# A change to a kernel

A Trainium2 kernel in raw Bass. Each change is traced through the code before it is run; then its result is given, and at the end why.

## The inputs

From the reference program:

~~~python
kernel_name = 'mk_adj_resnorm_d2_adj_r2_095f83'
~~~

The reference program's inputs, by name, type and shape:

~~~text
x: float32 [32, 256, 128]
adj: float32 [256, 256]
L0_gnn_W1: float32 [128, 128]
L0_gnn_b1: float32 [128]
L0_gnn_W2: float32 [128, 128]
L0_gnn_b2: float32 [128]
L1_gnn_Wg0: float32 [128, 128]
L1_gnn_bg0: float32 [128]
L1_gnn_Wg1: float32 [128, 128]
L1_gnn_bg1: float32 [128]
L1_gnn_Wih: float32 [4, 512, 128]
L1_gnn_Whh: float32 [4, 512, 128]
L1_gnn_bih: float32 [4, 512]
L1_gnn_bhh: float32 [4, 512]
~~~

## The kernel

This version passes the check below. Parts that the changes do not touch are left out, as marked.

~~~python
from contextlib import ExitStack
import concourse.bass as bass
from concourse import mybir
ALU = mybir.AluOpType
ACT = mybir.ActivationFunctionType
F32 = mybir.dt.float32
AX_X = mybir.AxisListType.X
P = 128
T = 2
N = T * P
LN_EPS = 1e-5
TINY = 1e-30
POINTS = 7
ROUNDS = 6
BIG = 1e38
FLOOR = 1e-37
DEFLATE = 8.0 * 2.0 ** -24
class Chain:
    def __init__(self, engine, sem, base=0):
        self.engine, self.sem, self.base, self.n = engine, sem, base, 0
    def post(self, ins):
        self.n += 1
        ins.then_inc(self.sem, 1)
    def wait(self, n):
        self.engine.wait_ge(self.sem, self.base + n)
    def __call__(self, ins):
        self.n += 1
        ins.then_inc(self.sem, 1)
        self.engine.wait_ge(self.sem, self.base + self.n)
def spectral_lstm_kernel(nc, x, adj, W1, b1, W2, b2, Wg0, bg0, Wg1, bg1, Wih, Whh, bih, bhh, out):
    B = x.shape[0]
    with ExitStack() as ctx:
        def sb(name, shape, dt=F32):
            return ctx.enter_context(nc.sbuf_tensor(name, shape, dt))
        def sem(name):
            return ctx.enter_context(nc.semaphore(name))
        banks = [ctx.enter_context(nc.psum_tensor(f"bank{i}", [P, 512], F32)) for i in range(8)]
        GR = 4
        H = P // 2
# ... lines 40 to 44 left out
        A = sb("A", [P, T, N + 1])
        I_vec = sb("I_vec", [P, T, N + 1])
        I_ = I_vec[:, :, 0:N]
# ... lines 48 to 52 left out
        QT = sb("QT", [P, T, N])
# ... lines 54 to 56 left out
        U = sb("U", [P, T, N])
        UT = sb("UT", [P, T, N])
        S = sb("S", [P, T, N])
# ... lines 60 to 70 left out
        NB = sb("NB", [P, N])
        junk = sb("junk", [P, T, N])
        Aa = sb("Aa", [P, T])
        VP = [sb(f"VP{i}", [P, 4, T]) for i in range(2)]
# ... lines 75 to 84 left out
        F = GR * POINTS
        GRID = H * F
# ... lines 87 to 112 left out
        Z = sb("Z", [P, T, N])
        ZT = sb("ZT", [P, T, N])
# ... lines 115 to 124 left out
        D = P
        C = B // 8
        CHUNKS = B // C
        CW = C * D
        xs = sb("xs", [P, T, B * D])
        G = sb("G", [P, T, B * D])
# ... lines 131 to 140 left out
        WT = [sb("WihT", [P, 16, P]), sb("WhhT", [P, 16, P])]
# ... lines 142 to 152 left out
        MV = sb("MV", [P, T, B, 2])
# ... lines 154 to 157 left out
        def tiles(flat):
            return flat.rearrange("p (t n) -> p t n", t=T)
        def sequences(flat):
            return flat.rearrange("p (c n) -> p c n", c=C)
# ... lines 162 to 178 left out
        JOBS = []
# ... lines 180 to 187 left out
        NJ = len(JOBS)
        GATES = [3 if s_ == 0 else 4 for _, s_, _, _, _ in JOBS]
        NG = sum(GATES)
        PAIRS = CHUNKS // 2
        def jobs_before(i, k, s):
            return i * 2 * NJ + 2 * k + s
        def acts_before(i, k, s):
            return i * 2 * NG + 2 * sum(GATES[:k]) + s * GATES[k]
        def prods_before(i, k, s):
            later = [2 if step else 0 for _, step, _, _, _ in JOBS]
            return i * 2 * sum(later) + 2 * sum(later[:k]) + s * later[k]
        def shaped(flat, shape):
            n = 1
            for k in shape:
                n *= k
            return flat[:, 0:n] if len(shape) == 1 else flat[:, 0:n].rearrange("p (c w) -> p c w", c=shape[0])
# ... lines 204 to 230 left out
        p_ready = sem("p_ready")
# ... lines 232 to 245 left out
        v_kept = sem("v_kept")
        cols_ready = sem("cols_ready")
        (lead_ready, sign_ready, signed_ready, nb_ready, h_ready, rh_ready, minus_ready, k_ready, g_ready,
         s2_ready, half_done) = [
# ... lines 250 to 274 left out
        PHASES = [(k, k + N // 8, k) for k in range(0, N, N // 8)]
        def qtmp_before(j, t0):
            return j * 2 if t0 == 0 else j + P
        MS_FIRST = 2 * (P - 1) + 10
        MS_LINKS = MS_FIRST + 3
        QC = P // 4
        def pivots_done(i):
            return 2 + 2 * i
        W_LOADS = 8
        CONSTS = 8 + POINTS
# ... lines 285 to 309 left out
        def _(pool):
# ... lines 311 to 343 left out
            for j0, j1, c0 in PHASES:
                t0 = c0 // P
                with pool.Fori(j0, j1) as j:
                    for t in range(t0, T):
                        pool.wait_ge(qtmp_ready, 1 + qtmp_before(j, t0) + t - t0 + 1)
                        nc.gpsimd.tensor_tensor(QT[:, t, :], QT[:, t, :], qtmp[:, t, :],
                                                ALU.add).then_inc(QT_done, 1)
# ... lines 351 to 372 left out
        def _(act):
# ... lines 374 to 383 left out
            for j0, j1, c0 in PHASES:
                t0 = c0 // P
                with act.Fori(j0 // 2, j1 // 2) as half_j:
                    for odd in range(2):
# ... lines 388 to 392 left out
                        for src, dst in ((A, col_A), (I_vec, col_I), (below, col_below)):
                            ins = nc.scalar.activation(dst[:, t0:T], src[:, t0:T, bass.ds(j + 1, 1)].squeeze(2),
                                                       ACT.Copy)
                        ins.then_inc(cols_ready, 1)
                        act.wait_ge(nrv_ready, n)
                        act.wait_ge(qrow_ready, act.snap(half_j * 2 + (odd + 2)))
                        act.wait_ge(QT_done, qtmp_before(j, t0) + 1)
                        for t in range(t0, T):
                            nc.scalar.activation(qtmp[:, t, :], banks[5][:, 0:N], ACT.Copy,
                                                 scale=parts_of[1 - odd][:, 0, t:t + 1]).then_inc(qtmp_ready, 1)
# ... lines 403 to 468 left out
        def _(pe):
# ... lines 470 to 483 left out
            for k in range(8):
# ... lines 485 to 490 left out
                ins.then_inc(wT_ready, 1)
            def over_rows(out_ap, lhs, rhs, t0):
                for t in range(t0, T):
                    ins = nc.tensor.matmul(out_ap, lhs(t), rhs(t), start=(t == t0), stop=(t == T - 1))
                return ins
            pe.wait_ge(deg_ready, 1)
# ... lines 497 to 503 left out
            for j0, j1, c0 in PHASES:
                t0, w = c0 // P, N - c0
                with pe.Fori(j0 // 2, j1 // 2) as half_j:
                    for odd in range(2):
# ... lines 508 to 510 left out
                        over_rows(banks[odd][:, 0:w + 1], lambda t: I_vec[:, t, N:N + 1].to_broadcast([P, P]),
                                  lambda t: I_vec[:, t, c0:N + 1], t0).then_inc(arow_ready, 1)
                        pe.wait_ge(v_kept, n)
                        pe.wait_ge(QT_done, qtmp_before(j, t0) + 1)
                        over_rows(banks[5][:, 0:N], lambda t: VP[1 - odd][:, 0, t:t + 1].to_broadcast([P, P]),
                                  lambda t: QT[:, t, :], t0).then_inc(qrow_ready, 1)
                        pe.wait_ge(p_ready, n)
                        over_rows(banks[2][:, 0:w + 1], lambda t: VP[odd][:, 1, t:t + 1].to_broadcast([P, P]),
                                  lambda t: I_vec[:, t, c0:N + 1], t0).then_inc(prow_ready, 1)
            pe.wait_ge(diag_ready, 1)
            for t in range(T):
# ... lines 522 to 525 left out
            with pe.Fori(0, CHUNKS) as c:
                for t in range(T):
                    pe.wait_ge(xst_ready, c * T + t + 1)
                    for b in range(C):
                        ins = nc.tensor.transpose(banks[1 + t][:, b * P:(b + 1) * P], xst[:, t, b * P:(b + 1) * P],
                                                  ident[:])
                    ins.then_inc(xT_ready, 1)
                for t in range(T):
                    pe.wait_ge(xT_saved, c * T + t + 1)
                    if t == 0:
                        pe.wait_ge(G_saved, 1 + c * T)
                    for b in range(C):
                        ins = nc.tensor.matmul(banks[3 + t][:, b * P:(b + 1) * P], xT[:, t, b * P:(b + 1) * P],
                                               W1s[:], start=True, stop=True)
                    ins.then_inc(G_ready, 1)
            pe.wait_ge(G_saved, 1 + CHUNKS * T)
            def search_products(n):
                pe.wait_ge(last_ready, n)
                nc.tensor.matmul(banks[6][:, 0:F], swap[:], last[:], start=True, stop=True).then_inc(partner_ready, 1)
                pe.wait_ge(count_ready, n)
                nc.tensor.matmul(banks[7][:, 0:F], pair[:], cnt[:], start=True, stop=True).then_inc(total_ready, 1)
            search_products(1)
            pe.wait_ge(spread_ready, 1)
            for k in range(4):
                nc.tensor.matmul(banks[k][:, 0:GRID // 4], ones[:],
                                 spread_cnt[:, k * (H // 4):(k + 1) * (H // 4), :].rearrange("p h f -> p (h f)"),
                                 start=True, stop=True).then_inc(allcnt_ready, 1)
            with pe.Fori(0, ROUNDS - 1) as r:
                search_products(pe.snap(r + 2))
            pe.wait_ge(q_ready, 1)
            for k in range(2):
                nc.tensor.matmul(banks[6 + k][:, :], swap[:], q4[:, k * 512:(k + 1) * 512], start=True,
                                 stop=True).then_inc(qswap_ready, 1)
            pe.wait_ge(amax_ready, 2)
            nc.tensor.matmul(banks[0][:, 0:2], ones[:], pv[:, 0:2], start=True, stop=True).then_inc(alam_ready, 1)
            pe.wait_ge(Z_ready, T)
            for t in range(T):
                for s in range(T):
                    ins = nc.tensor.transpose(banks[t][:, s * P:(s + 1) * P], Z[:, s, t * P:(t + 1) * P], ident[:])
                ins.then_inc(ZT_ready, 1)
            pe.wait_ge(ZT_saved, 2)
            def square(bank, lhsT, rhs):
                for m in range(T):
                    for k in range(T):
                        ins = nc.tensor.matmul(banks[bank][:, m * N:(m + 1) * N], lhsT[:, k, m * P:(m + 1) * P],
                                               rhs[:, k, :], start=(k == 0), stop=(k == T - 1))
                return ins
            square(2, QT, ZT).then_inc(Uraw_ready, 1)
            square(3, ZT, QT).then_inc(Uraw_ready, 1)
            pe.wait_ge(Uraw_saved, 2)
            square(4, U, U).then_inc(gram_ready, 1)
            pe.wait_ge(gram_saved, 1)
            square(5, UT, Xp).then_inc(U_ready, 1)
            square(6, Xp, UT).then_inc(U_ready, 1)
            pe.wait_ge(U_saved, 2)
            with pe.Fori(0, PAIRS) as i:
                pe.wait_ge(aggb_ready, 1 + i * (2 * T))
                for s in range(2):
                    for m in range(T):
                        for k in range(T):
                            ins = nc.tensor.matmul(banks[4 * s + m][:, :], U[:, k, m * P:(m + 1) * P],
                                                   G[:, k, bass.ds(i * (2 * CW) + s * CW, CW)], start=(k == 0),
                                                   stop=(k == T - 1))
                        ins.then_inc(agg_ready, 1)
                pe.wait_ge(y_used, 1 + i * (2 * T))
                for s in range(2):
                    pe.wait_ge(relu_ready, (i * 2 + s + 1) * T)
                    for b in range(C):
                        o = banks[4 * s + 2 + b // 2][:, b % 2 * N:(b % 2 + 1) * N]
                        for k in range(T):
                            ins = nc.tensor.matmul(o, rls[s][:, k, b * P:(b + 1) * P], UT[:, k, :], start=(k == 0),
                                                   stop=(k == T - 1))
                        if b % 2:
                            ins.then_inc(ur_ready, 1)
                for s in range(2):
                    pe.wait_ge(ur_saved, (i * 2 + s + 1) * T)
                    for t in range(T):
                        for b in range(C):
                            ins = nc.tensor.matmul(banks[4 * s + 2 + t][:, b * P:(b + 1) * P],
                                                   urTs[s][:, b, t * P:(t + 1) * P], W2s[:], start=True, stop=True)
                        ins.then_inc(y_ready, 1)
            def gate_products(k, s, which, rhs, start, stop):
                wd, step, _, _, shape = JOBS[k]
                for g_ in (0, 2, 1, 3):
                    if g_ == 1 and step == 0:
                        continue
                    ins = nc.tensor.matmul(shaped(banks[4 * s + g_][:, :], shape),
                                           WT[which][:, 4 * (wd - 1) + g_, :], rhs, start=start, stop=stop)
                return ins
            def times_adj(src, s, done):
                for b in range(C):
                    o = banks[4 * s + 2 + b // 2][:, b % 2 * N:(b % 2 + 1) * N]
                    for k in range(T):
                        ins = nc.tensor.matmul(o, src[:, k, b * P:(b + 1) * P], adjT[:, k, :], start=(k == 0),
                                               stop=(k == T - 1))
                    if b % 2:
                        ins.then_inc(done, 1)
            with pe.Fori(0, PAIRS) as i:
                for s in range(2):
                    pe.wait_ge(x1s_ready, (i * 2 + s + 1) * T)
                    times_adj(x1c[s], s, ax_ready)
                for s in range(2):
                    pe.wait_ge(ax_saved, (i * 2 + s + 1) * T)
                    pe.wait_ge(x2_ready, 1 + i * (2 * T))
                    for t in range(T):
                        for b in range(C):
                            ins = nc.tensor.matmul(banks[4 * s + t][:, b * P:(b + 1) * P],
                                                   axT[s][:, b, t * P:(t + 1) * P], Wg0s[:], start=True, stop=True)
                        ins.then_inc(h1_ready, 1)
                for s in range(2):
                    pe.wait_ge(h1_saved, (i * 2 + s + 1) * T)
                    times_adj(h1[s], s, ah_ready)
                for s in range(2):
                    pe.wait_ge(ah_saved, (i * 2 + s + 1) * T)
                    for t in range(T):
                        nc.tensor.matmul(banks[4 * s + t][:, :], Wg1s[:],
                                         ahT[s][:, 2 * t:2 * t + 2, :].rearrange("p c n -> p (c n)"),
                                         start=True, stop=True).then_inc(h2_ready, 1)
                for k, (wd, step, seq, _, shape) in enumerate(JOBS):
                    for s in range(2):
                        if k == 0:
                            pe.wait_ge(h2_saved, (i * 2 + s + 1) * T)
                        else:
                            pe.wait_ge(act_done, acts_before(i, k - 1, s) + GATES[k - 1])
                        if k >= 2 and step == 0:
                            pe.wait_ge(hid_ready, jobs_before(i, k - 1, s) + 1)
                        ins = gate_products(k, s, 0, seq(hc[s]), True, step == 0)
                        if step > 0:
                            pe.wait_ge(hid_ready, jobs_before(i, k - 1, s) + 1)
                            ins = gate_products(k, s, 1, shaped(hid[s], shape), False, True)
                        ins.then_inc(gates_ready, 1)
                for s in range(2):
                    pe.wait_ge(hid_ready, jobs_before(i, NJ - 1, s) + 1)
                    for t in range(T):
                        for b in range(C):
                            ins = nc.tensor.transpose(banks[4 * s + t][:, b * P:(b + 1) * P],
                                                      hc[s][:, b, t * P:(t + 1) * P], ident[:])
                        ins.then_inc(hT_ready, 1)
        @block.vector
        def _(dve):
            V = nc.vector
            link = Chain(dve, dve_link)
            dve.wait_ge(consts, CONSTS)
            dve.wait_ge(loaded_adj, 16)
            for t in range(T):
                dve.wait_ge(adjT_ready, t + 1)
                V.tensor_copy(adjT[:, t, :], banks[t][:, 0:N]).then_inc(adjT_saved, 1)
            dve.wait_ge(adjT_saved, T)
            link(V.tensor_tensor(S[:], adj_sb[:], adjT[:], ALU.add))
            V.tensor_scalar(S[:], S[:], 0.5, None, ALU.mult).then_inc(S_ready, 1)
            dve.wait_ge(S_ready, 1)
            V.tensor_tensor(msk[:], S[:], I_, ALU.mult).then_inc(S_ready, 1)
            dve.wait_ge(colsum_ready, 1)
            link(V.tensor_copy(rowD[:], banks[3][:, 0:N]))
            link(V.scalar_tensor_tensor(out=rowA[:], in0=banks[2][:, 0:N], scalar=2.0, in1=rowD[:],
                                        op0=ALU.mult, op1=ALU.subtract))
            V.tensor_scalar(rowB[:], rowA[:], TINY, None, ALU.max).then_inc(deg_ready, 1)
            dve.wait_ge(gw_loaded, 64)
            V.tensor_tensor(bstage[:, 0, :], bstage[:, 0, :], bstage[:, 1, :], ALU.add).then_inc(bias_ready, 1)
            dve.wait_ge(degroot_ready, 1)
            link(V.reciprocal(rowD[:], rowC[:]))
            link(V.tensor_tensor(rowD[:], rowD[:], rowB[:], ALU.mult))
            link(V.tensor_tensor(rowC[:], rowC[:], rowD[:], ALU.add))
            link(V.tensor_scalar(rowC[:], rowC[:], 0.5, None, ALU.mult))
            link(V.reciprocal(rowD[:], rowC[:]))
            link(V.tensor_scalar(rowB[:], rowA[:], 0.0, None, ALU.is_gt))
            link(V.tensor_tensor(rowD[:], rowD[:], rowB[:], ALU.mult))
            for t in range(T):
                link(V.tensor_tensor(wk[:, t, :], I_[:, t, :], rowD[:], ALU.mult))
                link(V.tensor_reduce(dinv_col[:, t:t + 1], wk[:, t, :], AX_X, ALU.add))
                link(V.tensor_tensor(wk[:, t, :], I_[:, t, :], rowA[:], ALU.mult))
                link(V.tensor_tensor(wk[:, t, :], wk[:, t, :], S[:, t, :], ALU.subtract))
                link(V.scalar_tensor_tensor(out=A[:, t, 0:N], in0=wk[:, t, :], scalar=dinv_col[:, t:t + 1],
                                            in1=rowD[:], op0=ALU.mult, op1=ALU.mult))
            link(V.tensor_reduce(sm[:, 0:1], below[:, 0, 0:N], AX_X, ALU.add))
            link(V.tensor_scalar(sm[:, 1:2], lower_half[:], -1.0, float(H), ALU.add, ALU.mult))
            for g in range(GR):
                link(V.tensor_scalar(eigidx[:, g:g + 1], sm[:, 0:1], sm[:, 1:2], float(g * H), ALU.add, ALU.add))
            link(V.memset(A[:, :, N:N + 1], 0.0))
            V.tensor_tensor(vec_col, A[:, :, 0], below[:, :, 0], ALU.mult).then_inc(a_ready, 1)
            for j0, j1, c0 in PHASES:
                t0, w = c0 // P, N - c0
                ts = slice(t0, T)
                with dve.Fori(j0 // 2, j1 // 2) as half_j:
                    for odd in range(2):
                        j = half_j * 2 + odd
                        n, n1 = dve.snap(j + 1), dve.snap(j + 2)
                        arow = banks[odd]
                        prow = banks[2]
                        lead = bass.ds(j + 1 - c0, 1)
                        parts, vp = parts_of[odd], VP[odd]
                        a_lead, nb, v_lead = leads[:, 0:1], leads[:, 1:2], leads[:, 2:3]
                        dve.wait_ge(arow_ready, n)
                        V.tensor_scalar(sigma, arow[:, w:w + 1], TINY, None, ALU.max).then_inc(sigma_ready, 1)
                        V.tensor_scalar(a_lead, arow[:, lead], 1.0, None, ALU.mult).then_inc(lead_ready, 1)
                        dve.wait_ge(A_done, n)
                        def times_column(t):
                            V.tensor_tensor_reduce(out=junk[:, t, 0:w], in0=A[:, t, c0:N], in1=arow[:, 0:w],
                                                   scale=1.0, scalar=0.0, op0=ALU.mult, op1=ALU.add,
                                                   accum_out=Aa[:, t:t + 1])
                        times_column(t0)
                        dve.wait_ge(qrow_ready, n)
                        dve.wait_ge(qtmp_ready, 1 + qtmp_before(j, t0))
                        dve.wait_ge(lead_ready, n)
                        V.tensor_scalar(sgh[:], a_lead, 0.0, -0.5, ALU.is_ge, ALU.add).then_inc(sign_ready, 1)
                        dve.wait_ge(root_ready, n)
                        V.reciprocal(sm[:, 0:1], root)
                        dve.wait_ge(sign_ready, n)
                        V.tensor_tensor(signed_sr[:], sr[:], sgh[:].to_broadcast([P, 2]), ALU.mult).then_inc(signed_ready, 1)
                        if t0 == 0:
                            times_column(1)
                        dve.wait_ge(cols_ready, n)
                        dve.wait_ge(signed_ready, n)
                        V.scalar_tensor_tensor(out=nb, in0=sm[:, 0:1], scalar=signed_sr[:, 0:1],
                                               in1=signed_sr[:, 1:2], op0=ALU.mult, op1=ALU.add).then_inc(nb_ready, 1)
                        V.tensor_scalar(minus_flag[:], sigma, TINY, -1.0, ALU.is_gt, ALU.mult)
                        dve.wait_ge(nb_ready, n)
                        V.scalar_tensor_tensor(out=vec_col[:, ts], in0=col_I[:, ts], scalar=nb, in1=vec_col[:, ts],
                                               op0=ALU.mult, op1=ALU.add).then_inc(v_ready, 1)
                        V.scalar_tensor_tensor(out=vp[:, 1, ts], in0=col_A[:, ts], scalar=nb, in1=Aa[:, ts],
                                               op0=ALU.mult, op1=ALU.add).then_inc(p_ready, 1)
                        V.scalar_tensor_tensor(out=sm[:, 2:3], in0=a_lead, scalar=nb, in1=sigma,
                                               op0=ALU.mult, op1=ALU.add).then_inc(h_ready, 1)
                        dve.wait_ge(v_ready, n)
                        V.tensor_scalar(vp[:, 0, ts], vec_col[:, ts], 1.0, None, ALU.mult).then_inc(v_kept, 1)
                        dve.wait_ge(h_ready, n)
                        V.reciprocal(sm[:, 3:4], sm[:, 2:3]).then_inc(rh_ready, 1)
                        V.tensor_tensor(v_lead, a_lead, nb, ALU.add)
                        dve.wait_ge(v_kept, n1)
                        V.tensor_tensor(vp[:, 2:4, ts], vp[:, 0:2, ts],
                                        col_below[:, ts].unsqueeze(1).to_broadcast([P, 2, T - t0]), ALU.mult)
                        dve.wait_ge(rh_ready, n)
                        V.tensor_tensor(sm[:, 4:5], sm[:, 3:4], minus_flag[:], ALU.mult).then_inc(minus_ready, 1)
                        V.tensor_tensor(base_col[:, ts], col_A[:, ts], col_below[:, ts], ALU.mult)
                        minus_rh = sm[:, 4:5]
                        dve.wait_ge(minus_ready, n)
                        V.tensor_tensor(sm[:, 6:7], v_lead, minus_rh, ALU.mult)
                        V.tensor_tensor(parts[:, :, ts], vp[:, :, ts], minus_rh.unsqueeze(2).to_broadcast([P, 4, T - t0]),
                                        ALU.mult).then_inc(nrv_ready, 1)
                        dve.wait_ge(nrv_ready, n1)
                        V.scalar_tensor_tensor(out=base_col[:, ts], in0=parts[:, 3, ts], scalar=v_lead,
                                               in1=base_col[:, ts], op0=ALU.mult, op1=ALU.add)
                        V.tensor_scalar(arow[:, lead], v_lead, 1.0, None, ALU.mult)
                        dve.wait_ge(prow_ready, n)
                        V.tensor_scalar(sm[:, 7:8], prow[:, w:w + 1], sm[:, 6:7], prow[:, lead], ALU.mult,
                                        ALU.add).then_inc(k_ready, 1)
                        V.tensor_tensor(sm[:, 5:6], prow[:, w:w + 1], minus_rh, ALU.mult).then_inc(g_ready, 1)
                        dve.wait_ge(k_ready, n)
                        V.scalar_tensor_tensor(out=vec_col[:, ts], in0=parts[:, 2, ts], scalar=sm[:, 7:8],
                                               in1=base_col[:, ts], op0=ALU.mult, op1=ALU.add).then_inc(a_ready, 1)
                        for t in range(t0, T):
                            ins = V.scalar_tensor_tensor(out=A[:, t, c0:N], in0=prow[:, 0:w],
                                                         scalar=parts[:, 0, t:t + 1], in1=A[:, t, c0:N],
                                                         op0=ALU.mult, op1=ALU.add)
                            if t == t0:
                                dve.wait_ge(g_ready, n)
                                V.scalar_tensor_tensor(out=s2[:, ts], in0=parts[:, 0, ts], scalar=sm[:, 5:6],
                                                       in1=parts[:, 1, ts], op0=ALU.mult,
                                                       op1=ALU.add).then_inc(s2_ready, 1)
                        ins.then_inc(half_done, 1)
                        V.tensor_scalar(NB[:, bass.ds(j, 1)], nb, 1.0, None, ALU.mult)
                        dve.wait_ge(s2_ready, n)
                        for t in range(t0, T):
                            if t > t0:
                                dve.wait_ge(half_done, n)
                            ins = V.scalar_tensor_tensor(out=A[:, t, c0:N], in0=arow[:, 0:w],
                                                         scalar=s2[:, t:t + 1], in1=A[:, t, c0:N],
                                                         op0=ALU.mult, op1=ALU.add)
                        ins.then_inc(A_done, 1)
            dve.wait_ge(A_done, 1 + N)
            V.tensor_tensor(msk[:], A[:, :, 0:N], I_, ALU.mult).then_inc(diag_ready, 1)
            link(V.memset(NB[:, N - 1:N], 0.0))
            link(V.memset(e2s[:, 0:1], 0.0))
            link(V.tensor_tensor(e2s[:, 1:N], NB[:, 0:N - 1], NB[:, 0:N - 1], ALU.mult))
            link(V.tensor_scalar(e2s[:], e2s[:], FLOOR, -1.0, ALU.max, ALU.mult))
            link(V.tensor_scalar(e_row[:], NB[:], -1.0, None, ALU.mult))
            dve.wait_ge(drow_ready, 1)
            dve.wait_ge(wT_saved, 8)
            link(V.tensor_copy(d_row[:], banks[0][:, 0:N]))
            link(V.tensor_tensor(rowB[:], e_row[:], NB[:], ALU.max))
            link(V.tensor_reduce(sm[:, 0:1], d_row[:], AX_X, ALU.max))
            link(V.tensor_reduce(sm[:, 1:2], rowB[:], AX_X, ALU.max))
            link(V.tensor_reduce(sm[:, 2:3], d_row[:], AX_X, ALU.min))
            link(V.tensor_scalar(sm[:, 3:4], sm[:, 1:2], 2.002, sm[:, 0:1], ALU.mult, ALU.add))
            link(V.tensor_scalar(sm[:, 4:5], sm[:, 1:2], -2.002, sm[:, 2:3], ALU.mult, ALU.add))
            link(V.tensor_tensor(width[:], sm[:, 3:4], sm[:, 4:5], ALU.subtract))
            link(V.tensor_tensor(sm[:, 5:6], width[:], sm[:, 3:4], ALU.max))
            link(V.tensor_scalar(sm[:, 6:7], sm[:, 4:5], -1.0, None, ALU.mult))
            link(V.tensor_tensor(sm[:, 5:6], sm[:, 5:6], sm[:, 6:7], ALU.max))
            link(V.scalar_tensor_tensor(out=sm[:, 4:5], in0=sm[:, 5:6], scalar=-1e-5, in1=sm[:, 4:5],
                                        op0=ALU.mult, op1=ALU.add))
            link(V.scalar_tensor_tensor(out=width[:], in0=sm[:, 5:6], scalar=2e-5, in1=width[:],
                                        op0=ALU.mult, op1=ALU.add))
            for g in range(GR):
                link(V.tensor_scalar(lo[:, g:g + 1], sm[:, 4:5], 1.0, None, ALU.mult))
            link(V.tensor_tensor_scan(out=steps_row[:], data0=ones[:, 0:F], data1=ones[:, 0:F], initial=0.0,
                                      op0=ALU.add, op1=ALU.bypass))
            link(V.tensor_scalar(sm[:, 0:1], eigidx[:, 0:1], float(F), None, ALU.mult))
            link(V.tensor_scalar(steps_row[:], steps_row[:], sm[:, 0:1], 1.0 / (GRID + 1), ALU.add, ALU.mult))
            link(V.memset(dd[:, 0:1], 0.0))
            link(V.memset(e2d[:, 0:1], 0.0))
            link(V.tensor_copy(dd[0:H, :], d_row[0:H, :]))
            link(V.tensor_copy(dd[H:P, :], d_row[H:P, ::-1]))
            link(V.tensor_copy(e2d[0:H, 1:N], e2s[0:H, 1:N]))
            link(V.tensor_copy(e2d[H:P, 1:N], e2s[H:P, N - 1:0:-1]))
            V.tensor_scalar(pts[:], steps_row[:], width[:, 0:1], lo[:, 0:1], ALU.mult, ALU.add).then_inc(pts_ready, 1)
            def pivots(chain, steps, shifted, pivot, width_, quarter=None):
                for i in range(1, steps):
                    if quarter and i % QC == 0:
                        quarter(i // QC)
                    chain(V.reciprocal(inv[:, 0:width_], pivot(i - 1)))
                    chain(V.scalar_tensor_tensor(out=pivot(i), in0=inv[:, 0:width_], scalar=e2d[:, i:i + 1],
                                                 in1=shifted(i), op0=ALU.mult, op1=ALU.add))
            def count_below(ms, n, cells):
                dve.wait_ge(pts_ready, n)
                ms(V.tensor_tensor(dx[:, 0:QC, :], dd[:, 0:QC].unsqueeze(2).to_broadcast([P, QC, F]),
                                   pts[:].unsqueeze(1).to_broadcast([P, QC, F]), ALU.subtract))
                ms(V.tensor_copy(q[:, 0, :], dx[:, 0, :]))
                pivots(ms, P, lambda i: dx[:, i, :], lambda i: q[:, i, :], F,
                       lambda c: dve.wait_ge(dx_ready, 3 * (n - 1) + c))
                V.tensor_scalar(last[:], q[:, P - 1, :], -BIG, BIG, ALU.max, ALU.min).then_inc(last_ready, 1)
                dve.wait_ge(last_ready, n)
                ms.post(V.tensor_scalar(q[:, 3 * QC:P, :], q[:, 3 * QC:P, :], 0.0, None, ALU.is_lt))
                ms.post(V.tensor_scalar(gneg[:], last[:], 0.0, None, ALU.is_lt))
                ms.wait(ms.n - 1)
                dve.wait_ge(negative_ready, n)
                ms(V.tensor_reduce(cnt[:], q[:, 2 * QC:P, :].rearrange("p n f -> p f n"), AX_X, ALU.add))
                dve.wait_ge(partner_ready, n)
                ms(V.reciprocal(inv[:], banks[6][:, 0:F]))
                ms(V.scalar_tensor_tensor(out=inv[:], in0=inv[:], scalar=e2s[:, P:P + 1], in1=last[:],
                                          op0=ALU.mult, op1=ALU.add))
                ms(V.tensor_scalar(inv[:], inv[:], 0.0, None, ALU.is_lt))
                ms(V.tensor_tensor(inv[:], inv[:], gneg[:], ALU.subtract))
                V.scalar_tensor_tensor(out=cnt[:], in0=inv[:], scalar=lower_half[:, 0:1], in1=cnt[:],
                                       op0=ALU.mult, op1=ALU.add).then_inc(count_ready, 1)
                ms(V.tensor_scalar(width[:], width[:], 1.0 / cells, None, ALU.mult))
                dve.wait_ge(total_ready, n)
            def step_up(ms):
                ms(V.scalar_tensor_tensor(out=lo[:], in0=moved[:], scalar=width[:, 0:1], in1=lo[:],
                                          op0=ALU.mult, op1=ALU.add))
            ms = Chain(dve, ms_link)
            count_below(ms, 1, GRID + 1)
            assert ms.n == MS_FIRST, ms.n
            V.tensor_tensor(spread_cnt[:], banks[7][:, 0:F].unsqueeze(1).to_broadcast([P, H, F]),
                            ident[:, 0:H].unsqueeze(2).to_broadcast([P, H, F]), ALU.mult).then_inc(spread_ready, 1)
            for k in range(4):
                dve.wait_ge(allcnt_ready, k + 1)
                for g in range(GR):
                    link(V.tensor_scalar(dx_flat[:, 0:GRID // 4], banks[k][:, 0:GRID // 4], eigidx[:, g:g + 1],
                                         0.0, ALU.is_le, ALU.add, accum_out=below_e[:, g, k:k + 1]))
            link(V.tensor_reduce(moved[:], below_e[:], AX_X, ALU.add))
            step_up(link)
            with dve.Fori(0, ROUNDS - 1) as r:
                ms = Chain(dve, ms_link, MS_FIRST + r * MS_LINKS)
                V.scalar_tensor_tensor(out=pts[:].rearrange("p (g f) -> p g f", g=GR),
                                       in0=frac[:].unsqueeze(1).to_broadcast([P, GR, POINTS]),
                                       scalar=width[:, 0:1], in1=lo[:].unsqueeze(2).to_broadcast([P, GR, POINTS]),
                                       op0=ALU.mult, op1=ALU.add).then_inc(pts_ready, 1)
                count_below(ms, dve.snap(r + 2), POINTS + 1)
                ms(V.tensor_tensor(inv[:].rearrange("p (g f) -> p g f", g=GR),
                                   banks[7][:, 0:F].rearrange("p (g f) -> p g f", g=GR),
                                   eigidx[:].unsqueeze(2).to_broadcast([P, GR, POINTS]), ALU.is_le))
                ms(V.tensor_reduce(moved[:], inv[:].rearrange("p (g f) -> p g f", g=GR), AX_X, ALU.add))
                step_up(ms)
                assert ms.n == MS_LINKS, ms.n
            link(V.tensor_scalar(width[:], width[:], 0.5, None, ALU.mult))
            link(V.tensor_scalar(lamg[:], lo[:], width[:, 0:1], None, ALU.add))
            link(V.tensor_copy(lam[0:H, :], lamg[0:H, 0:T]))
            link(V.tensor_copy(lam[H:P, :], lamg[H:P, T:GR]))
            V.tensor_tensor(pv[:, 0:1], lam[:, 0:1], I_[:, 0, 0:1], ALU.mult).then_inc(amax_ready, 1)
            V.tensor_tensor(pv[:, 1:2], lam[:, 1:2], I_[:, 1, N - 1:N], ALU.mult).then_inc(amax_ready, 1)
            link(V.tensor_tensor(dx4.rearrange("p (n g) -> p n g", g=GR), dd[:].unsqueeze(2).to_broadcast([P, N, GR]),
                                 lamg[:].unsqueeze(1).to_broadcast([P, N, GR]), ALU.subtract))
            link(V.tensor_copy(q4[:, 0:GR], dx4[:, 0:GR]))
            tw = Chain(dve, tw_link)
            pivots(tw, N, lambda i: dx4[:, i * GR:(i + 1) * GR], lambda i: q4[:, i * GR:(i + 1) * GR], GR)
            V.tensor_scalar(q4, q4, -BIG, BIG, ALU.max, ALU.min).then_inc(q_ready, 1)
            dve.wait_ge(q_ready, 1)
            own = q4.rearrange("p (n g) -> p g n", g=GR)
            tw(V.tensor_copy(top[0:H], own[0:H, 0:T, :]))
            tw(V.tensor_copy(bottom[H:P], own[H:P, T:GR, ::-1]))
            dve.wait_ge(qswap_ready, 2)
            for k in range(2):
                other = banks[6 + k][:, :].rearrange("p (n g) -> p g n", g=GR)
                tw(V.tensor_copy(bottom[0:H, :, N - (k + 1) * P:N - k * P], other[0:H, 0:T, ::-1]))
                tw(V.tensor_copy(top[H:P, :, k * P:(k + 1) * P], other[H:P, T:GR, :]))
            vec = Chain(dve, vec_link)
            for t in range(T):
                down, up = top[:, t, :], bottom[:, t, :]
                vec(V.tensor_tensor(gam[:, t, :], down, up, ALU.add))
                vec(V.tensor_scalar(wk[:, t, :], d_row[:], lam[:, t:t + 1], None, ALU.subtract))
                vec(V.tensor_tensor(gam[:, t, :], gam[:, t, :], wk[:, t, :], ALU.subtract))
                vec(V.scalar_tensor_tensor(out=gam[:, t, :], in0=gam[:, t, :], scalar=-1.0, in1=gam[:, t, :],
                                           op0=ALU.mult, op1=ALU.max))
                vec(V.tensor_reduce(moved[:, t:t + 1], gam[:, t, :], AX_X, ALU.min))
                vec(V.tensor_scalar(msk[:, t, :], gam[:, t, :], moved[:, t:t + 1], None, ALU.is_le))
                vec(V.tensor_tensor_scan(out=wk[:, t, :], data0=msk[:, t, :], data1=msk[:, t, :], initial=0.0,
                                         op0=ALU.add, op1=ALU.bypass))
                vec(V.tensor_scalar(wk[:, t, :], wk[:, t, :], 1.0, None, ALU.is_equal))
                vec(V.tensor_tensor(msk[:, t, :], msk[:, t, :], wk[:, t, :], ALU.mult))
                vec(V.reciprocal(rF[:, t, :], down))
                vec(V.tensor_tensor(rF[:, t, :], rF[:, t, :], NB[:], ALU.mult))
                vec(V.reciprocal(rB[:, t, :], up))
                vec(V.memset(rB[:, t, 0:1], 0.0))
                vec(V.tensor_tensor(rB[:, t, 1:N], rB[:, t, 1:N], NB[:, 0:N - 1], ALU.mult))
                for r_ in (rF, rB):
                    vec(V.tensor_scalar(r_[:, t, :], r_[:, t, :], -3e38, 3e38, ALU.max, ALU.min))
                vec(V.tensor_tensor_scan(out=wk[:, t, ::-1], data0=rF[:, t, ::-1], data1=msk[:, t, ::-1],
                                         initial=0.0, op0=ALU.mult, op1=ALU.add))
                vec(V.tensor_tensor_scan(out=Z[:, t, :], data0=rB[:, t, :], data1=msk[:, t, :],
                                         initial=0.0, op0=ALU.mult, op1=ALU.add))
                vec(V.tensor_tensor(Z[:, t, :], Z[:, t, :], wk[:, t, :], ALU.add))
                vec(V.tensor_tensor(Z[:, t, :], Z[:, t, :], msk[:, t, :], ALU.subtract))
                vec(V.tensor_tensor(wk[:, t, :], Z[:, t, :], Z[:, t, :], ALU.mult))
                ins = V.tensor_reduce(nsq[:, t:t + 1], wk[:, t, :], AX_X, ALU.add)
                if t < T - 1:
# ... lines 942 to 953 left out
            K = N // 16 - 1
# ... lines 955 to 962 left out
            def spread(row):
                return row.unsqueeze(1).to_broadcast([P, T, K])
            def every16(first):
                return slice(first, first + 16 * (K - 1) + 1, 16)
# ... lines 967 to 1048 left out
            def over_batches(tile):
                return tile.unsqueeze(1).to_broadcast([P, C, D])
            STATS = 2 * T * C + T + 1
# ... lines 1052 to 1138 left out
_INS = ['x', 'adj', 'L0_gnn_W1', 'L0_gnn_b1', 'L0_gnn_W2', 'L0_gnn_b2', 'L1_gnn_Wg0', 'L1_gnn_bg0', 'L1_gnn_Wg1',
        'L1_gnn_bg1', 'L1_gnn_Wih', 'L1_gnn_Whh', 'L1_gnn_bih', 'L1_gnn_bhh']
def kernel(**inputs):
# ... lines 1142 to 1147 left out
    for name in _INS:
        a = _np.ascontiguousarray(inputs[name])
        arrays[f"in_{name}_dram"] = a
        args.append(nc.dram_tensor(f"in_{name}_dram", a.shape, _mybir.dt.from_np(a.dtype), kind="ExternalInput").ap())
    args.append(nc.dram_tensor("out_0_dram", inputs['x'].shape, F32, kind="ExternalOutput").ap())
# ... lines 1153 to 1156 left out
~~~

## The check

Each version is built for the chip and then run in the instruction-level simulator with its race detector on. The run must end, and the outputs must be finite and agree with the reference within bounds. A version can fail by a data race, a semaphore race, a deadlock, NaN or inf, wrong values, a read of memory that it has not written, or a refusal by the build. The simulator fills memory that was never written with NaN and refuses most reads of bytes that still belong to an earlier tile.

## Change 1, to the kernel above

~~~diff
--- before.py
+++ after.py
@@ -723,7 +723,8 @@
                             V.tensor_tensor_reduce(out=junk[:, t, 0:w], in0=A[:, t, c0:N], in1=arow[:, 0:w],
                                                    scale=1.0, scalar=0.0, op0=ALU.mult, op1=ALU.add,
                                                    accum_out=Aa[:, t:t + 1])
-                        times_column(t0)
+                        if t0 == 0:
+                            times_column(0)
                         dve.wait_ge(qrow_ready, n)
                         dve.wait_ge(qtmp_ready, 1 + qtmp_before(j, t0))
                         dve.wait_ge(lead_ready, n)
@@ -734,10 +735,12 @@
                         V.tensor_tensor(signed_sr[:], sr[:], sgh[:].to_broadcast([P, 2]), ALU.mult).then_inc(signed_ready, 1)
                         if t0 == 0:
                             times_column(1)
-                        dve.wait_ge(cols_ready, n)
                         dve.wait_ge(signed_ready, n)
                         V.scalar_tensor_tensor(out=nb, in0=sm[:, 0:1], scalar=signed_sr[:, 0:1],
                                                in1=signed_sr[:, 1:2], op0=ALU.mult, op1=ALU.add).then_inc(nb_ready, 1)
+                        if t0 == 1:
+                            times_column(1)
+                        dve.wait_ge(cols_ready, n)
                         V.tensor_scalar(minus_flag[:], sigma, TINY, -1.0, ALU.is_gt, ALU.mult)
                         dve.wait_ge(nb_ready, n)
                         V.scalar_tensor_tensor(out=vec_col[:, ts], in0=col_I[:, ts], scalar=nb, in1=vec_col[:, ts],
~~~

### Trace

1. Hunks in order.
- Hunk 1: `times_column(t0)` becomes `if t0 == 0: times_column(0)`. This touches `junk`, `A`, `arow` (bank 0 or 1) and `Aa`.
- Hunk 2a: `dve.wait_ge(cols_ready, n)` leaves its place before the `nb` instruction.
- Hunk 2b: after the `nb` instruction come `if t0 == 1: times_column(1)` and then the moved `cols_ready` wait. No semaphore, shape or slice changes.

2. Which trips change? PHASES has c0 = 0, 32, 64, ..., 224, with t0 = c0 // 128.
- For c0 = 0..96 (j = 0..127), t0 = 0. `times_column(0)` stays in its old place, `times_column(1)` is unchanged, and only the cols wait moves.
- For c0 = 128..224 (j = 128..255), t0 = 1. `times_column(1)` moves from before the `qrow_ready` wait to after `nb`.
- Every trip still runs each needed column once. The counts are unaffected, because `times_column` increments nothing.

3. Does the later `cols_ready` wait expose anything? It orders the reads of `col_I`, `col_A` and `col_below`, which ACT writes. The `nb` instruction reads `sm[:, 0:1]` and `signed_sr`, and neither is an ACT column. `minus_flag` reads `sigma`. The first column reader is the `vec_col` update, `in0=col_I[:, ts]`, which still comes after the wait. In the printed lines `nb` is read only on the vector queue. The previous trip's last read, `V.tensor_scalar(NB[...], nb, ...)`, is issued before the final A update, and `dve.wait_ge(A_done, n)` covers that update early in this trip. The move itself closes.

4. Are the inputs of the moved reduction in order? At j = 128, n = 129, c0 = 128, w = 128, odd = 0. It reads `A[:, 1, 128:256]` and bank 0 columns 0..127. `wait_ge(arow_ready, 129)` and `wait_ge(A_done, 129)` both stand ahead of it. The bank is overwritten at `lead` only by `V.tensor_scalar(arow[:, lead], v_lead, ...)`, which comes after `nrv_ready` n1. That signal is posted by an instruction issued behind the reduction, so the write-after-read on this queue closes. The operands and engine are the same as before, so they are legal.

5. Who reads `Aa`, and which wait covers its write? The reader is `V.scalar_tensor_tensor(out=vp[:, 1, ts], in0=col_A[:, ts], scalar=nb, in1=Aa[:, ts], ...)`, which posts `p_ready`.
- At t0 = 0, e.g. j = 0, n = 1: both reductions are issued before `nb`. The `nb` instruction posts `nb_ready`, and `wait_ge(nb_ready, n)` comes before the reader. A completion of `nb` follows both accumulations on the strict FIFO queue. This is ordered.
- At t0 = 1 before the change: the reduction preceded the sign, `signed_sr` and `nb` instructions, so the `signed_ready` and `nb_ready` waits covered it.

6. The same question at t0 = 1 after the change, j = 128, n = 129. The vector queue runs:
- `nb`, which posts `nb_ready`;
- `times_column(1)`, which writes `Aa[:, 1:2]` and posts nothing;
- wait `cols_ready` 129;
- `minus_flag`, which posts nothing;
- wait `nb_ready` 129;
- the `vec_col` update, which posts `v_ready`;
- the reader of `Aa[:, 1:2]`.

`nb_ready` is posted by an instruction in front of the reduction, so it says nothing about the reduction's completion. `cols_ready` is posted by ACT after its column copies, and no printed wait makes those copies depend on this reduction. The `v_ready` wait comes only after the reader. No semaphore path therefore leads from the write of `Aa[:, 1:2]` to its read.

7. Does queue order replace the wait? On its VectorE page the Trainium skill says the drain between vector instructions does not make a same-engine read-after-write safe, and that the compiler treats it as needing a semaphore. It also reports that one intervening vector instruction removed the stale read in measurement. Here `minus_flag` and the `vec_col` update intervene, so the value read may well be right on silicon. That observation is not a semaphore edge, though. The printed loop puts a later-posted wait between every such write and read: `sm[:, 0:1]` is covered by `signed_ready`, `minus_flag` by `rh_ready`, `base_col` by `nrv_ready`. A detector that orders by semaphores finds the pair unordered.

8. Middle and last trips: j = 192 (w = 64) and j = 255 (w = 32) have the same sequence, so all 128 trips with t0 = 1 repeat the gap. `junk[:, 1, 0:w]` is rewritten only a trip later, after `A_done`, and is clean.

9. Other effects: `p_ready`, `v_kept` and `nrv_ready` keep their producers and counts, so no wait starves and no increment becomes ambiguous. PE's product from `vp[:, 1]` waits for `p_ready` as before. The omitted ACT and PE lines are partly unseen, but they cannot order two vector instructions with no wait standing between them that depends on the first.

10. Weighing: the one fault is the accumulator `Aa[:, 1:2]`, written after the instruction that posts `nb_ready` and read with no covering wait, first at j = 128. It is present on every schedule. Wrong values would be secondary, as two instructions intervene. The forecast is a data race report on `Aa`.

Verdict before the run: it fails with a data race (chance of passing: 8 in 100).

### Result

The version failed with a data race.

~~~text
RaceCondition: Single-core race (core 0)
READ(Aa) without proper synchronization with prior op WRITE(Aa) which is DVE instruction #4265, but this READ is only synchronized with DVE instructions through #4264.
Prior Instruction I-2862 : DVE TENSOR_TENSOR_REDUCE out=[dt.float32@junk_set+256:[[512, 128], [1, 128]], dt.float32@Aa_set+1:[[2, 128], [1, 1]]] in=[dt.float32@A_set+385:[[514, 128], [1, 128]], dt.float32@bank0_set:[[512, 128], [1, 128]], 0, 1] isa_opcode=174 verify=True op_name=TENSOR_TENSOR_REDUCE rd1_en=True subdim=0 shape=CustomDveShape.TTSS imm2=0.0 row=1 perf_max=0 stateful=False 
Current Instruction I-2867 : DVE TensorScalarPtr out=[dt.float32@VP0_set+3:[[8, 128], [1, 1]]] in=[dt.float32@col_A_set+1:[[2, 128], [1, 1]], dt.float32@leads_set+1:[[3, 128], [1, 1]], dt.float32@Aa_set+1:[[2, 128], [1, 1]]] op0=AluOpType.mult reverse0=False op1=AluOpType.add reverse1=False apply_transpose=False is_tensor_scalar_addr=False is_scalar_tensor_tensor=True is_tensor_tensor_scan=False negate_second_output=False  update:S[p_ready]++1
~~~

## Trying a fix

Step 6 found this. WRITE(Aa), #4265, is I-2862, the reduction on `junk_set+256`; reader I-2867 writes `VP0_set+3` and is synchronized only through #4264, the `nb` instruction. Waiting for `v_ready`, posted behind the reduction, before the reader supplies the order and leaves both moves in place.

~~~diff
--- before.py
+++ after.py
@@ -746,9 +746,9 @@
                         V.scalar_tensor_tensor(out=vec_col[:, ts], in0=col_I[:, ts], scalar=nb, in1=vec_col[:, ts],
                                                op0=ALU.mult, op1=ALU.add).then_inc(v_ready, 1)
-                        V.scalar_tensor_tensor(out=vp[:, 1, ts], in0=col_A[:, ts], scalar=nb, in1=Aa[:, ts],
-                                               op0=ALU.mult, op1=ALU.add).then_inc(p_ready, 1)
                         V.scalar_tensor_tensor(out=sm[:, 2:3], in0=a_lead, scalar=nb, in1=sigma,
                                                op0=ALU.mult, op1=ALU.add).then_inc(h_ready, 1)
                         dve.wait_ge(v_ready, n)
+                        V.scalar_tensor_tensor(out=vp[:, 1, ts], in0=col_A[:, ts], scalar=nb, in1=Aa[:, ts],
+                                               op0=ALU.mult, op1=ALU.add).then_inc(p_ready, 1)
                         V.tensor_scalar(vp[:, 0, ts], vec_col[:, ts], 1.0, None, ALU.mult).then_inc(v_kept, 1)
                         dve.wait_ge(h_ready, n)
~~~

The `v_ready` post stands behind the reduction, so its wait now covers `Aa` in every trip. The reader stays ahead of the `v_kept` post, so the `v_kept` wait at `n1` still covers `vp[:, 1]` before `vp[:, 0:2]` is read. All counts stay, and the `sm[:, 2:3]` write keeps its `h_ready` wait. The remaining risk is a left-out line that takes `h_ready` as proof of the `vp[:, 1]` write, which is unlikely. Chance of passing: 93 in 100.

The patched version passed the check.

The run confirms that with the `v_ready` wait ahead of the `Aa` reader the check passes; the patched version was not run on a chip. The patch cures the fault and keeps both moves. It gives up issuing the `vp[:, 1, ts]` update before that wait, so `p_ready` is posted behind it. Moving only `dve.wait_ge(v_ready, n)` to just before the old place of the reader would give the same cover.

## Why change 1 failed

The deciding rule, from the message and the VectorE page: a vector read needs a wait or an explicit drain that covers the earlier vector write; queue order is not enough. In the kernel before the change, `times_column(t0)` preceded `nb`, so the `nb_ready` wait covered it.

Harm on a chip is unclear: one intervening vector instruction removed the staleness in the page's measurement, and here two intervene. Not run on a chip.

The trace in hindsight. Steps 6 and 7 decided it, and both hold: `nb_ready` is posted in front of the reduction, and queue order does not replace a wait.

The failing run settles that two intervening instructions do not satisfy the checker. The patched version shows that a wait on the later of those two, the `vec_col` update, does. Neither run settles whether the value would be stale on silicon. Step 9 and the `cols_ready` part of step 6 rested partly on left-out ACT lines.

To carry over. When an instruction without its own increment is moved past a posting instruction on the same vector queue, check that some wait before its reader is still met by an instruction issued after it. Intervening vector instructions do not count as that wait for the checker.
